# A change to a kernel

A Trainium2 kernel in Tile for eight cores. Each change is traced through the code before it is run; then its result is given, and at the end why.

## The inputs

From the reference program:

~~~python
kernel_name = 'mk_sandwich_d2_jaxref_r4_b7c72c'
~~~

The reference program's inputs, by name, type and shape, before any split over the cores:

~~~text
L0_attn_x: bfloat16 [8, 512, 512]
L0_ffn_factors: bfloat16 [8, 512, 512]
L0_ffn_bias: bfloat16 [512]
L1_attn_norm_scale: bfloat16 [512]
L1_attn_split_scale: bfloat16 [512]
L1_attn_Wq: bfloat16 [512, 512]
L1_attn_Wk: bfloat16 [128, 512]
L1_attn_Wv: bfloat16 [128, 512]
L1_attn_Wo: bfloat16 [512, 512]
L1_ffn_gate_w: bfloat16 [1408, 512]
L1_ffn_up_w: bfloat16 [1408, 512]
L1_ffn_down_w: bfloat16 [512, 1408]
L1_ffn_gate_s: bfloat16 [1408]
L1_ffn_up_s: bfloat16 [1408]
L1_ffn_down_s: bfloat16 [512]
~~~

## The kernel

This version passes the check below.

~~~python
from concourse import bass, mybir
from concourse.masks import make_identity
F32 = mybir.dt.float32
BF = mybir.dt.bfloat16
ACTF = mybir.ActivationFunctionType
OP = mybir.AluOpType
AX = mybir.AxisListType
ALL = ("core_a", "core_b", "hbm")
EPS = 1e-5
NT = 4
D = 512
def input_shard_spec():
    return {
        "L0_attn_x": (ALL, None, None),
        "L0_ffn_factors": (None, ALL, None),
        "L1_attn_Wq": (ALL, None),
        "L1_attn_Wk": (ALL, None),
        "L1_attn_Wv": (ALL, None),
        "L1_attn_Wo": (None, ALL),
        "L1_ffn_gate_w": (ALL, None),
        "L1_ffn_up_w": (ALL, None),
        "L1_ffn_down_w": (None, ALL),
        "L1_ffn_gate_s": (ALL,),
        "L1_ffn_up_s": (ALL,),
    }
def kernel(tc, ins, outs):
    nc = tc.nc
    V, S, G, T = nc.vector, nc.scalar, nc.gpsimd, nc.tensor
    RG = [list(range(8))]
    out = outs[0]
    ins = {k: v[tuple(slice(None) for _ in v.shape)] for k, v in ins.items()}
    sb_cm = tc.tile_pool(name="sb", bufs=1)
    ps_cm = tc.tile_pool(name="ps", bufs=1, space=bass.MemoryType.PSUM)
    with sb_cm as sb, ps_cm as ps:
        def bank(name, tag, bufs):
            return ps.tile([128, 512], F32, name=name, tag=tag, bufs=bufs)
        def sc(name):
            return bank(name, "sc", 2)
        def po_(name):
            return bank(name, "po", 2)
        def acc(name):
            return bank(name, "ff", 3)
        def ch(name):
            return bank(name, "ch", 1)
        def tp(name):
            return ps.tile([128, 4, 128], BF, name=name, tag="ch", bufs=1)
        def ptile(name, shape, dt=F32, bufs=1, tag=None):
            return sb.tile(shape, dt, name=name, tag=tag or name, bufs=bufs)
        S.preload_act_table_set("natural_log_exp_and_others")
        xt = ptile("xt", [128, NT, D], BF)
        for t in range(NT):
            nc.sync.dma_start(out=xt[:, t, :], in_=ins["L0_attn_x"][0, t * 128:(t + 1) * 128, :])
        fac = ptile("fac", [128, 4, D], BF)
        for a in range(4):
            nc.sync.dma_start(out=fac[:, a, :], in_=ins["L0_ffn_factors"][2 * a:2 * a + 2].rearrange("b d e -> (b d) e"))
        vec = ptile("vec", [128, 128], BF)
        aw = ptile("aw", [128, D], BF)
        wo = ptile("wo", [128, 4, 64], BF)
        gn0 = ptile("gn0", [128, D], BF)
        gn1 = ptile("gn1", [128, D], BF)
        un0 = ptile("un0", [128, D], BF)
        un1 = ptile("un1", [128, D], BF)
        dn = ptile("dn", [128, 4, 176], BF)
        bb = ptile("bb", [128, D], BF)
        warm = ptile("warm", [128, D], BF)
        V.memset(warm[:], 0.0)
        ident = ptile("ident", [128, 128], BF)
        make_identity(nc, ident[:])
        epst = ptile("epst", [128, 1])
        V.memset(epst[:], EPS)
        avg = ptile("avg", [128, 128], BF)
        V.memset(avg[:], 1.0 / D)
        G.memset(vec[:], 0.0)
        nhalf = ptile("nhalf", [128, 1])
        G.memset(nhalf[:], -0.5)
        nc.sync.dma_start(out=vec[0:4, :], in_=ins["L1_attn_norm_scale"].rearrange("(a b) -> a b", b=128))
        nc.sync.dma_start(out=vec[4:8, :], in_=ins["L1_attn_split_scale"].rearrange("(a b) -> a b", b=128))
        nc.sync.dma_start(out=aw[0:64, :], in_=ins["L1_attn_Wq"][:, :])
        nc.sync.dma_start(out=aw[64:80, :], in_=ins["L1_attn_Wk"][:, :])
        nc.sync.dma_start(out=aw[80:96, :], in_=ins["L1_attn_Wv"][:, :])
        nc.sync.dma_start(out=vec[8:12, :], in_=ins["L1_ffn_down_s"].rearrange("(a b) -> a b", b=128))
        for i, nm in enumerate(("L1_ffn_gate_s", "L1_ffn_up_s")):
            nc.sync.dma_start(out=vec[12 + 2 * i:13 + 2 * i, :], in_=ins[nm][0:128].unsqueeze(0))
            nc.sync.dma_start(out=vec[13 + 2 * i:14 + 2 * i, 0:48], in_=ins[nm][128:176].unsqueeze(0))
        nc.sync.dma_start(out=bb[:], in_=ins["L0_ffn_bias"].unsqueeze(0).broadcast_to((128, D)))
        nc.sync.dma_start(out=wo[:], in_=ins["L1_attn_Wo"].rearrange("(b p) h -> p b h", p=128))
        nc.sync.dma_start(out=gn0[:], in_=ins["L1_ffn_gate_w"][0:128, :])
        nc.sync.dma_start(out=gn1[0:48, :], in_=ins["L1_ffn_gate_w"][128:176, :])
        nc.sync.dma_start(out=un0[:], in_=ins["L1_ffn_up_w"][0:128, :])
        nc.sync.dma_start(out=un1[0:48, :], in_=ins["L1_ffn_up_w"][128:176, :])
        nc.sync.dma_start(out=dn[:], in_=ins["L1_ffn_down_w"].rearrange("(b p) i -> p b i", p=128))
        F8 = ptile("F8", [128, 4, D], BF)
        A8 = ptile("A8", [128, 8, 4, 96], BF)
        WO8 = ptile("WO8", [128, 4, D], BF)
        GU8 = ptile("GU8", [128, 8, 4, 352], BF)
        D8 = ptile("D8", [128, 8, D], BF)
        DR8 = ptile("DR8", [128, 3, D], BF)
        OB = [ptile(f"OB{t}", [128, 8, D], BF) for t in range(NT)]
        coll = tc.collective(
            replica_groups=RG, sems=10,
            shared_outs=[F8[:], A8[:], WO8[:], GU8[:], D8[:], DR8[:]] + [o[:] for o in OB])
        cc = coll.__enter__()
        def bcast(dst, src, pat, k, sizes=None):
            inc = cc.remote_dma_broadcast_einops(dst, src, remote_sem=cc.sems[k], repeat=pat, sizes=sizes)
            cc.wait_inc(cc.sems[k], inc, acquire=[dst])
        def run(gens):
            live = [[t0, i, g] for i, (t0, g) in enumerate(gens)]
            while live:
                live.sort(key=lambda e: (e[0], e[1]))
                e = live[0]
                try:
                    e[0] += next(e[2])
                except StopIteration:
                    live.remove(e)
        def low(gen, off):
            while True:
                with tc.high_priority(offset=-off):
                    try:
                        d = next(gen)
                    except StopIteration:
                        return
                yield d
        def small(name, w=1, bufs=4):
            return sb.tile([128, w], F32, name=name, tag=name, bufs=bufs)
        def bn(src, name):
            st = sb.tile([128, 6], F32, name="st", tag="st", bufs=4)
            V.bn_stats(st[:], src)
            mv = small("mv_" + name, 2)
            V.bn_aggr(mv[:], st[:])
            return mv
        def pow_rstd(v, scale, name):
            a = small("pa_" + name)
            G.tensor_scalar(a[:], v, scale, EPS, OP.mult, OP.add)
            r = small("pr_" + name)
            G.tensor_tensor(r[:], a[:], nhalf[:], OP.pow)
            return r
        def act_pow(v, scale, bias, p, name):
            a = small("la_" + name)
            S.activation(a[:], v, ACTF.Ln, scale=scale, bias=bias)
            r = small("lr_" + name)
            S.activation(r[:], a[:], ACTF.Exp, scale=p)
            return r
        def center_evac(p, rows, dst, scale):
            tmp = sb.tile([128, D], BF, name="cev", tag="cev", bufs=2)
            sm = small("cevs")
            S.activation(tmp[0:rows, :], p[0:rows, :], ACTF.Copy, scale=scale, accum_out=sm[0:rows, :])
            mn = small("cevm")
            V.tensor_scalar(mn[0:rows, :], sm[0:rows, :], 1.0 / D, None, OP.mult)
            V.tensor_scalar(dst, tmp[0:rows, :], mn[0:rows, :], None, OP.subtract)
        def keep_warm(n, w=512):
            pz = sc("warmp")
            for _ in range(n):
                T.matmul(pz[:, 0:w], lhsT=warm[:, 0:128], rhs=warm[:, 0:w], start=True, stop=True)
        keep_warm(9)
        sel = ptile("sel", [128, 64], BF)
        h = ptile("h", [128, NT, D], BF)
        Sp = [(po_ if i < 2 else acc)(f"S{i}") for i in range(4)]
        hT = ptile("hT", [128, 4, 512], BF)
        m0, r0 = [], []
        def ln0(t):
            V.tensor_scalar(h[:, t, :], xt[:, t, :], m0[t][:, 0:1], r0[t][:], OP.subtract, OP.mult)
            for i in range(4):
                T.matmul(Sp[i][:], lhsT=h[:, t, i * 128:(i + 1) * 128], rhs=h[:, t, :], start=(t == 0), stop=(t == NT - 1))
        for t in range(NT):
            mv = bn(xt[:, t, :], "x")
            m0.append(mv)
            r0.append(act_pow(mv[:, 1:2], 1.0, epst[:], -0.5, "x"))
            if t == 0:
                V.tensor_tensor(sel[:], ident[:, 0:64], ident[:, 64:128], OP.add)
            if t >= 1:
                ln0(t - 1)
        ln0(NT - 1)
        def gen_F():
            pF = sc("pF")
            for a in range(4):
                T.matmul(pF[0:64, :], lhsT=sel[:], rhs=fac[:, a, :], start=(a == 0), stop=(a == 3))
            yield 1.0
            Fm = ptile("Fm", [64, D], BF)
            center_evac(pF, 64, Fm[:], 8.0 ** -0.5)
            bcast(F8[:], Fm[:], "R (k j) e -> S (R j) k e", 0, {"j": 16})
            yield 0.1
        vT = ptile("vT", [128, 16])
        nsT = ptile("nsT", [128, 4])
        Am0 = ptile("Am0", [128, 4, 96], BF)
        Am = ptile("Am", [128, 4, 96], BF)
        WT = ptile("WT", [128, 4, 512], BF)
        V1 = ptile("V1", [128, 4, 2, 65], BF)
        G.memset(V1[:, :, :, 64:65], 1.0)
        AQ = ptile("AQ", [128, 4, 4, 2, 64], BF)
        AK = ptile("AK", [128, 4, 8, 16], BF)
        def hTt(t, eng):
            p = tp("hTp")
            for j in range(4):
                T.transpose(p[:, j, :], h[:, t, j * 128:(j + 1) * 128], ident[:])
            (V.tensor_copy if eng == "v" else S.copy)(hT[:, :, t * 128:(t + 1) * 128], p[:])
        def gen_soft(i):
            nm = small("nmax")
            V.tensor_reduce(nm[:], Sp[i][:], axis=AX.X, op=OP.max, negate=True)
            yield 0.8
            P = sb.tile([128, D], BF, name="P", tag="P", bufs=4)
            Z = small("Z0")
            S.activation(P[:], Sp[i][:], ACTF.Exp, bias=nm[:], accum_out=Z[:])
            yield 0.8
            rz = small("rz0")
            V.reciprocal(rz[:], Z[:])
            dz = sb.tile([128, 128], BF, name="dz", tag="dz", bufs=4)
            V.tensor_scalar(dz[:], ident[:], rz[:], None, OP.mult)
            yield 0.4
            pw = sc("pw")
            for j in range(4):
                T.matmul(pw[:, j * 128:(j + 1) * 128], lhsT=P[:, j * 128:(j + 1) * 128], rhs=dz[:], start=True, stop=True)
            yield 0.6
            (S.copy if i % 2 == 0 else V.tensor_copy)(WT[:, :, i * 128:(i + 1) * 128], pw[:].rearrange("p (j c) -> p j c", j=4))
        def gen_hT():
            for t in range(NT):
                hTt(t, "v")
                yield 1.0
        def gen_A():
            vp = tp("vp")
            T.transpose(vp[:, 0, :], vec[:], ident[:])
            yield 0.4
            V.tensor_copy(vT[:], vp[:, 0, 0:16])
            V.tensor_tensor(nsT[:], vT[:, 0:4], vT[:, 4:8], OP.mult)
            pA = acc("pA")
            pAv = pA[:, 0:384].rearrange("p (k o) -> p k o", k=4)
            for k in range(4):
                T.matmul(pAv[:, k, :], lhsT=aw[0:96, k * 128:(k + 1) * 128], rhs=ident[0:96, 0:96], start=True, stop=True)
            yield 0.8
            V.tensor_tensor(Am0[:], pAv, nsT[:].unsqueeze(2).broadcast_to((128, 4, 96)), OP.mult)
            yield 0.8
            pC = acc("pC")
            for k in range(4):
                T.matmul(pC[:, 0:96], lhsT=avg[:], rhs=Am0[:, k, :], start=(k == 0), stop=(k == 3))
            yield 0.6
            V.tensor_tensor(Am[:], Am0[:], pC[:, 0:96].unsqueeze(1).broadcast_to((128, 4, 96)), OP.subtract)
            bcast(A8[:].rearrange("p r k o -> p r (k o)"), Am[:].rearrange("p k o -> p (k o)"), "R p f -> S p R f", 1)
            yield 0.1
        def gen_bias():
            bs = small("bs")
            S.activation(bb[:], bb[:], ACTF.Copy, accum_out=bs[:])
            bm = small("bm")
            G.tensor_scalar(bm[:], bs[:], 1.0 / D, None, OP.mult)
            G.tensor_scalar(bb[:], bb[:], bm[:], None, OP.subtract)
            yield 0.1
        def gen_AQ():
            for k in range(4):
                G.tensor_copy(AQ[:, k], A8[:, :, k, 0:64].rearrange("p (g m) o -> p m g o", g=2))
                G.tensor_copy(AK[:, k], A8[:, :, k, 64:80])
                yield 0.8
        for i in range(4):
            for _ in gen_soft(i):
                pass
        run([(0, gen_F()), (0.4, gen_hT()), (1.0, gen_A()), (6.0, gen_bias())])
        def gen_wo():
            pW = sc("pW")
            for b in range(4):
                T.matmul(pW[0:64, b * 128:(b + 1) * 128], lhsT=wo[:, b, :], rhs=ident[:], start=True, stop=True)
            yield 0.6
            Wom = ptile("Wom", [64, D], BF)
            center_evac(pW, 64, Wom[:], 1.0)
            bcast(WO8[:], Wom[:], "R (k j) e -> S (R j) k e", 2, {"j": 16})
            yield 0.1
        GR = ptile("GR", [128, 4, 2, 3, 8, 16], BF)
        def gen_gu():
            dg = [ptile(f"dgg{i}", [128, 128], BF) for i in range(4)]
            for i in range(4):
                G.tensor_scalar(dg[i][:], ident[:], vT[:, 12 + i:13 + i], None, OP.mult)
            yield 1.0
            GUm = ptile("GUm", [128, 4, 352], BF)
            for k in range(4):
                pg = sc("pg")
                ks = slice(k * 128, (k + 1) * 128)
                T.matmul(pg[:, 0:128], lhsT=gn0[:, ks], rhs=dg[0][:], start=True, stop=True)
                T.matmul(pg[:, 176:304], lhsT=un0[:, ks], rhs=dg[2][:], start=True, stop=True)
                T.matmul(pg[:, 128:176], lhsT=gn1[0:48, ks], rhs=dg[1][0:48, 0:48], start=True, stop=True)
                T.matmul(pg[:, 304:352], lhsT=un1[0:48, ks], rhs=dg[3][0:48, 0:48], start=True, stop=True)
                yield 0.5
                S.copy(GUm[:, k, :], pg[:, 0:352])
                yield 0.7
            bcast(GU8[:].rearrange("p r k o -> p r (k o)"), GUm[:].rearrange("p k o -> p (k o)"), "R p f -> S p R f", 3)
            yield 0.1
        def gen_d():
            dd = [ptile(f"dds{i}", [128, 128], BF) for i in range(4)]
            for i in range(4):
                G.tensor_scalar(dd[i][:], ident[:], vT[:, 8 + i:9 + i], 0.5, OP.mult, OP.mult)
            yield 1.0
            Dm = ptile("Dm", [128, D], BF)
            Drm = ptile("Drm", [48, D], BF)
            for half, (rows, dst) in enumerate(((128, Dm), (48, Drm))):
                pd = sc("pd")
                for b in range(4):
                    T.matmul(pd[0:rows, b * 128:(b + 1) * 128], lhsT=dn[:, b, half * 128:half * 128 + rows], rhs=dd[b][:], start=True, stop=True)
                yield 0.5
                center_evac(pd, rows, dst[:], 1.0)
                yield 0.7
            bcast(D8[:], Dm[:], "R p f -> S p R f", 4)
            bcast(DR8[:], Drm[:], "R (k j) e -> S (R j) k e", 5, {"j": 16})
            yield 0.1
        def gen_gr():
            for k in range(4):
                for u in range(2):
                    c0 = u * 176 + 128
                    G.tensor_copy(GR[:, k, u], GU8[:, :, k, c0:c0 + 48].rearrange("p r (j c) -> p j r c", j=3))
                    yield 0.5
        x1 = ptile("x1", [128, NT, D], BF)
        x2 = ptile("x2", [128, NT, D], BF)
        hin = ptile("hin", [128, NT, D], BF)
        h2T = ptile("h2T", [128, 4, 512], BF)
        qT = ptile("qT", [128, 4, 512], BF)
        kT = ptile("kT", [128, 512], BF)
        negM, s1 = [None] * NT, [None] * NT
        def ssq(src, bias, name):
            j = sb.tile([128, D], BF, name="junk", tag="junk", bufs=3)
            q = small("ssq_" + name)
            if bias is None:
                S.activation(j[:], src, ACTF.Square, accum_out=q[:])
            else:
                S.activation(j[:], src, ACTF.Square, bias=bias, accum_out=q[:])
            return q
        def transpose4(dst, views, eng):
            p = tp("trp")
            for k in range(4):
                T.transpose(p[:, k, :], views[k], ident[:])
            if eng == "v":
                V.tensor_copy(dst, p[:])
            else:
                S.copy(dst, p[:])
        def perm(ap):
            return ap.rearrange("p (k r j) -> p r k j", k=4, j=16)
        def unperm(ap):
            return ap.rearrange("p (r k j) -> p r k j", k=4, j=16)
        pos, first = {}, {}
        def att(s, tb):
            ss = slice(s * 128, (s + 1) * 128)
            if tb == 0:
                pos[s] = [po_(f"po{g}") for g in range(2)]
            pp = [sc("sT"), sc("sT")]
            for g in range(2):
                lo = g * 64
                T.matmul(pp[g][:], lhsT=kT[lo:lo + 64, tb * 128:(tb + 1) * 128], rhs=qT[lo:lo + 64, :, ss], start=True, stop=True)
            for g in range(2):
                pe = sb.tile([128, 4, 128], BF, name="pe", tag="pe", bufs=6)
                S.activation(pe[:], pp[g][:].rearrange("p (a b) -> p a b", a=4), ACTF.Exp, scale=0.125)
                for m in range(4):
                    im = T.matmul(pos[s][g][:, m * 65:(m + 1) * 65], lhsT=pe[:, m, :], rhs=V1[:, tb, g, :], start=(tb == 0 and m == 0), stop=(tb == 3 and m == 3))
                    if tb == 0 and m == 0:
                        first[s, g] = im
                    elif tb == 0:
                        tc.add_manual_dep(im.ins, first[s, g].ins.name, mybir.DependencyInfo(mybir.DependencyClass.NoSync, mybir.DependencyReason.DATA), reason="bank start")
            yield 0.0
        def att_early(s):
            for tb in range(3):
                for _ in att(s, tb):
                    pass
                yield 3.0
        def phase_a(t):
            ts = slice(t * 128, (t + 1) * 128)
            pc = acc("ctx")
            for j in range(4):
                T.matmul(pc[:], lhsT=hT[:, j, ts], rhs=WT[:, j, :], start=(j == 0), stop=(j == 3))
            yield 1.2
            mv = bn(pc[:], "c")
            yield 0.8
            r = act_pow(mv[:, 1:2], 1.0, epst[:], -0.5, "c")
            yield 0.7
            sh = ptile(f"sh{t}", [128, 1])
            V.tensor_scalar(sh[:], mv[:, 0:1], r[:], -1.0, OP.mult, OP.mult)
            nM = ptile(f"nM{t}", [128, 1])
            V.tensor_tensor(nM[:], sh[:], m0[t][:, 0:1], OP.subtract)
            V.scalar_tensor_tensor(x1[:, t, :], pc[:], r[:], xt[:, t, :], OP.mult, OP.add)
            s1[t] = sh
            negM[t] = nM
            yield 0.8
            q1 = ssq(x1[:, t, :], nM[:], "x1")
            h1T = sb.tile([128, 4, 128], BF, name="h1T", tag="h1T", bufs=2)
            h1 = sb.tile([128, D], BF, name="h1", tag="h1", bufs=2)
            V.tensor_scalar(perm(h1[:]), unperm(x1[:, t, :]), nM[:], None, OP.add)
            yield 0.4
            transpose4(h1T[:], [h1[:, k * 128:(k + 1) * 128] for k in range(4)], "v")
            yield 0.9
            sd = act_pow(q1[:], 1.0 / D, epst[:], 0.5, "s")
            e1 = small("e1")
            G.tensor_scalar(e1[:], q1[:], EPS / D, EPS * EPS, OP.mult, OP.add)
            pf = acc("ffn0")
            for k in range(4):
                T.matmul(pf[:], lhsT=h1T[:, k, :], rhs=F8[:, k, :], start=(k == 0), stop=False)
            yield 0.4
            dv = sb.tile([128, 128], BF, name="dv", tag="dv", bufs=2)
            V.tensor_scalar(dv[:], ident[:], sd[:], None, OP.mult)
            T.matmul(pf[:], lhsT=dv[:], rhs=bb[:], start=False, stop=True)
            yield 0.9
            q = ssq(pf[:], None, "f")
            r = act_pow(q[:], 1.0 / D, e1[:], -0.5, "f")
            yield 1.4
            V.scalar_tensor_tensor(x2[:, t, :], pf[:], r[:], x1[:, t, :], OP.mult, OP.add)
            yield 0.8
            q = ssq(x2[:, t, :], nM[:], "x2")
            ln = small("ln", 2)
            S.activation(ln[:, 0:1], q[:], ACTF.Ln, scale=1.0 / D)
            S.activation(ln[:, 1:2], q[:], ACTF.Ln, scale=1.0 / D, bias=epst[:])
            su = small("su", 2)
            S.activation(su[:], ln[:], ACTF.Exp, scale=0.5)
            yield 1.4
            dn2 = small("dn2", 2)
            V.scalar_tensor_tensor(dn2[:, 0:1], su[:, 1:2], 1e-8, su[:, 0:1], OP.mult, OP.add)
            rc = small("rc", 2)
            V.reciprocal(rc[:, 0:1], dn2[:, 0:1])
            h2 = sb.tile([128, D], BF, name="h2", tag="h2", bufs=2)
            V.tensor_scalar(h2[:], x2[:, t, :], rc[:, 0:1], None, OP.mult)
            S.activation(rc[:, 1:2], ln[:, 1:2], ACTF.Exp, scale=-0.5)
            G.tensor_scalar(hin[:, t, :], x2[:, t, :], nM[:], rc[:, 1:2], OP.add, OP.mult)
            yield 0.6
            transpose4(h2T[:, :, ts], [h2[:, k * 128:(k + 1) * 128] for k in range(4)], "v")
            yield 0.8
            pk = sc("pk")
            for k in range(4):
                T.matmul(pk[:, 0:128], lhsT=AK[:, k].rearrange("p r o -> p (r o)"), rhs=h2T[:, k, ts], start=(k == 0), stop=(k == 3))
            for k in range(4):
                T.matmul(pk[:, 128:256], lhsT=h2T[:, k, ts], rhs=A8[:, :, k, 80:96], start=(k == 0), stop=(k == 3))
            pq = sc("pq")
            for m in range(4):
                for k in range(4):
                    T.matmul(pq[:, m * 128:(m + 1) * 128], lhsT=AQ[:, k, m].rearrange("p g o -> p (g o)"), rhs=h2T[:, k, ts], start=(k == 0), stop=(k == 3))
            yield 0.7
            S.copy(kT[:, ts], pk[:, 0:128])
            S.copy(V1[:, t, :, 0:64], pk[:, 128:256].rearrange("p (g d) -> p g d", g=2))
            yield 0.8
            S.copy(qT[:, :, ts], pq[:].rearrange("p (m s) -> p m s", m=4))
        run([(3.0 * t, phase_a(t)) for t in range(NT)] + [(22.0, att_early(0)), (0.5, gen_AQ()), (1.0, low(gen_wo(), 120)), (3.0, low(gen_gu(), 120)), (9.0, low(gen_d(), 60)), (14.0, low(gen_gr(), 60))])
        zTs, x3ss = [None] * NT, [None] * NT
        def chain(s):
            ss = slice(s * 128, (s + 1) * 128)
            po = pos[s]
            on = sb.tile([128, D], BF, name="on", tag="on", bufs=2)
            for g in range(2):
                pov = po[g][:, 0:260].rearrange("p (m d) -> p m d", m=4)
                rz = small("rz1", 4)
                V.reciprocal(rz[:], pov[:, :, 64])
                V.tensor_tensor(on[:].rearrange("p (k r j) -> p r k j", k=4, j=16)[:, g * 4:(g + 1) * 4], pov[:, :, 0:64].rearrange("p m (k j) -> p m k j", j=16), rz[:].unsqueeze(2).unsqueeze(3).broadcast_to((128, 4, 4, 16)), OP.mult)
            onv = on[:].rearrange("p (k c) -> p k c", k=4)
            yield 1.2
            oT = sb.tile([128, 4, 128], BF, name="oT", tag="oT", bufs=2)
            transpose4(oT[:], [onv[:, k] for k in range(4)], "v")
            yield 0.8
            py = ch("py")
            T.matmul(py[:], lhsT=ident[:], rhs=hin[:, s, :], start=True, stop=False)
            for k in range(4):
                T.matmul(py[:], lhsT=oT[:, k, :], rhs=WO8[:, k, :], start=False, stop=(k == 3))
            yield 1.4
            q = ssq(py[:], None, "y")
            r = pow_rstd(q[:], 1.0 / D, "y")
            yield 1.6
            x3 = sb.tile([128, D], BF, name="x3", tag="x3", bufs=2)
            V.scalar_tensor_tensor(x3[:], py[:], r[:], x2[:, s, :], OP.mult, OP.add)
            yield 0.8
            q = ssq(x3[:], negM[s][:], "x3")
            r = pow_rstd(q[:], 1.0 / D, "x3")
            yield 1.6
            z = sb.tile([128, D], BF, name="z", tag="z", bufs=3)
            V.tensor_scalar(z[:], x3[:], negM[s][:], r[:], OP.add, OP.mult)
            x3s = sb.tile([128, D], BF, name="x3s", tag="x3s", bufs=2)
            x3ss[s] = x3s
            G.tensor_scalar(x3s[:], x3[:], s1[s][:], None, OP.add)
            yield 0.4
            zT = sb.tile([128, 4, 128], BF, name="zT", tag="zT", bufs=3)
            transpose4(zT[:], [z[:, k * 128:(k + 1) * 128] for k in range(4)], "v")
            yield 0.8
            zTs[s] = zT
        def ffn(s):
            ss = slice(s * 128, (s + 1) * 128)
            zT, x3s = zTs[s], x3ss[s]
            hd = sb.tile([128, 11, 128], BF, name="hd", tag="hd", bufs=2)
            for n0 in range(0, 11, 2):
                nn = min(2, 11 - n0)
                w = nn * 128
                pgu = acc("pgu")
                for u in range(2):
                    for n in range(n0, n0 + nn):
                        for k in range(4):
                            if n < 8:
                                lw = GU8[:, n, k, u * 176:u * 176 + 128]
                            else:
                                lw = GR[:, k, u, n - 8].rearrange("p r c -> p (r c)")
                            o = u * 256 + (n - n0) * 128
                            T.matmul(pgu[:, o:o + 128], lhsT=lw, rhs=zT[:, k, :], start=(k == 0), stop=(k == 3))
                th = sb.tile([128, 256], BF, name="th", tag="th", bufs=3)
                S.activation(th[:, 0:w], pgu[:, 0:w], ACTF.Tanh, scale=0.5)
                a = sb.tile([128, 256], BF, name="a", tag="a", bufs=3)
                V.scalar_tensor_tensor(a[:, 0:w], th[:, 0:w], 1.0, pgu[:, 256:256 + w], OP.add, OP.mult)
                V.tensor_tensor(hd[:, n0:n0 + nn, :], pgu[:, 0:w].rearrange("p (n s) -> p n s", s=128), a[:, 0:w].rearrange("p (n s) -> p n s", s=128), OP.mult)
                yield 0.1
            pz = acc("pz")
            for n in range(11):
                T.matmul(pz[:], lhsT=hd[:, n, :], rhs=(D8[:, n, :] if n < 8 else DR8[:, n - 8, :]), start=(n == 0), stop=(n == 10))
            yield 3.0
            q = ssq(pz[:], None, "z")
            r = pow_rstd(q[:], 1.0 / D, "z")
            yield 1.6
            ob = sb.tile([128, D], BF, name="ob", tag="ob", bufs=2)
            V.scalar_tensor_tensor(ob[:], pz[:], r[:], x3s[:], OP.mult, OP.add)
            yield 0.8
            bcast(OB[s][:], ob[:], "R p f -> S p R f", 6 + s)
            nc.sync.dma_start(out=out[:, ss, :].rearrange("r p f -> p r f"), in_=OB[s][:])
        def drain(g):
            for _ in g:
                pass
        drain(att(0, 3))
        drain(chain(0))
        for s in range(NT):
            if s + 1 < NT:
                for tb in range(4):
                    drain(att(s + 1, tb))
                drain(chain(s + 1))
            drain(ffn(s))
        coll.__exit__(None, None, None)
~~~

## The check

Each version is built for the chip and then run in the instruction-level simulator with its race detector on. The run must end, and the outputs must be finite and agree with the reference within bounds. A version can fail by a data race, a semaphore race, a deadlock, NaN or inf, wrong values, a read of memory that it has not written, or a refusal by the build. The simulator fills memory that was never written with NaN and refuses most reads of bytes that still belong to an earlier tile. Tile gives a tile its slot at its first write; tiles of one tag take their slots in the order in which the code first writes them, while other ready work may be reordered; a deadlock over slots is found when the kernel is built. The race detector takes semaphore waits and drains, with what follows from them, as order. Queue order serves between TensorE's matmuls and transposes, except in the row-tile case below; on another engine it does not order a compute instruction's write after an earlier compute instruction's read, whatever the distance. It also counts as data races, when nothing orders them, two engines on one PSUM bank and 32-partition quadrant, reads included; two matmuls from different row tiles of one tiling mode into one bank and quadrant; and two Pool instructions in which different Q7 cores both read or both write the same 16 partitions, the cores being counted from each operand's start partition. A wait on an engine's compute instruction covers its earlier compute instructions. Most reads of SBUF or PSUM bytes last written under another tensor's name are refused, padding included.

## Change 1, to the kernel above

~~~diff
--- before.py
+++ after.py
@@ -34,8 +34,8 @@
     with sb_cm as sb, ps_cm as ps:
         def bank(name, tag, bufs):
             return ps.tile([128, 512], F32, name=name, tag=tag, bufs=bufs)
-        def sc(name):
-            return bank(name, "sc", 2)
+        def sT_(name):
+            return ps.tile([128, 2, 512], F32, name=name, tag="sT", bufs=1)
         def po_(name):
             return bank(name, "po", 2)
         def acc(name):
@@ -148,7 +148,7 @@
             V.tensor_scalar(mn[0:rows, :], sm[0:rows, :], 1.0 / D, None, OP.mult)
             V.tensor_scalar(dst, tmp[0:rows, :], mn[0:rows, :], None, OP.subtract)
         def keep_warm(n, w=512):
-            pz = sc("warmp")
+            pz = po_("warmp")
             for _ in range(n):
                 T.matmul(pz[:, 0:w], lhsT=warm[:, 0:128], rhs=warm[:, 0:w], start=True, stop=True)
         keep_warm(9)
@@ -171,7 +171,7 @@
                 ln0(t - 1)
         ln0(NT - 1)
         def gen_F():
-            pF = sc("pF")
+            pF = po_("pF")
             for a in range(4):
                 T.matmul(pF[0:64, :], lhsT=sel[:], rhs=fac[:, a, :], start=(a == 0), stop=(a == 3))
             yield 1.0
@@ -193,6 +193,7 @@
             for j in range(4):
                 T.transpose(p[:, j, :], h[:, t, j * 128:(j + 1) * 128], ident[:])
             (V.tensor_copy if eng == "v" else S.copy)(hT[:, :, t * 128:(t + 1) * 128], p[:])
+        pws = []
         def gen_soft(i):
             nm = small("nmax")
             V.tensor_reduce(nm[:], Sp[i][:], axis=AX.X, op=OP.max, negate=True)
@@ -206,11 +207,13 @@
             dz = sb.tile([128, 128], BF, name="dz", tag="dz", bufs=4)
             V.tensor_scalar(dz[:], ident[:], rz[:], None, OP.mult)
             yield 0.4
-            pw = sc("pw")
+            if i == 0:
+                pws.append(sT_("pw01"))
+            pw = pws[0][:, i, :] if i < 2 else acc("pw")[:]
             for j in range(4):
                 T.matmul(pw[:, j * 128:(j + 1) * 128], lhsT=P[:, j * 128:(j + 1) * 128], rhs=dz[:], start=True, stop=True)
             yield 0.6
-            (S.copy if i % 2 == 0 else V.tensor_copy)(WT[:, :, i * 128:(i + 1) * 128], pw[:].rearrange("p (j c) -> p j c", j=4))
+            (S.copy if i % 2 == 0 else V.tensor_copy)(WT[:, :, i * 128:(i + 1) * 128], pw.rearrange("p (j c) -> p j c", j=4))
         def gen_hT():
             for t in range(NT):
                 hTt(t, "v")
@@ -221,14 +224,14 @@
             yield 0.4
             V.tensor_copy(vT[:], vp[:, 0, 0:16])
             V.tensor_tensor(nsT[:], vT[:, 0:4], vT[:, 4:8], OP.mult)
-            pA = acc("pA")
+            pA = ch("pA")
             pAv = pA[:, 0:384].rearrange("p (k o) -> p k o", k=4)
             for k in range(4):
                 T.matmul(pAv[:, k, :], lhsT=aw[0:96, k * 128:(k + 1) * 128], rhs=ident[0:96, 0:96], start=True, stop=True)
             yield 0.8
             V.tensor_tensor(Am0[:], pAv, nsT[:].unsqueeze(2).broadcast_to((128, 4, 96)), OP.mult)
             yield 0.8
-            pC = acc("pC")
+            pC = ch("pC")
             for k in range(4):
                 T.matmul(pC[:, 0:96], lhsT=avg[:], rhs=Am0[:, k, :], start=(k == 0), stop=(k == 3))
             yield 0.6
@@ -252,7 +255,7 @@
                 pass
         run([(0, gen_F()), (0.4, gen_hT()), (1.0, gen_A()), (6.0, gen_bias())])
         def gen_wo():
-            pW = sc("pW")
+            pW = po_("pW")
             for b in range(4):
                 T.matmul(pW[0:64, b * 128:(b + 1) * 128], lhsT=wo[:, b, :], rhs=ident[:], start=True, stop=True)
             yield 0.6
@@ -268,7 +271,7 @@
             yield 1.0
             GUm = ptile("GUm", [128, 4, 352], BF)
             for k in range(4):
-                pg = sc("pg")
+                pg = po_("pg")
                 ks = slice(k * 128, (k + 1) * 128)
                 T.matmul(pg[:, 0:128], lhsT=gn0[:, ks], rhs=dg[0][:], start=True, stop=True)
                 T.matmul(pg[:, 176:304], lhsT=un0[:, ks], rhs=dg[2][:], start=True, stop=True)
@@ -287,7 +290,7 @@
             Dm = ptile("Dm", [128, D], BF)
             Drm = ptile("Drm", [48, D], BF)
             for half, (rows, dst) in enumerate(((128, Dm), (48, Drm))):
-                pd = sc("pd")
+                pd = po_("pd")
                 for b in range(4):
                     T.matmul(pd[0:rows, b * 128:(b + 1) * 128], lhsT=dn[:, b, half * 128:half * 128 + rows], rhs=dd[b][:], start=True, stop=True)
                 yield 0.5
@@ -334,15 +337,15 @@
             ss = slice(s * 128, (s + 1) * 128)
             if tb == 0:
                 pos[s] = [po_(f"po{g}") for g in range(2)]
-            pp = [sc("sT"), sc("sT")]
+            pp = sT_("sT")
             for g in range(2):
                 lo = g * 64
-                T.matmul(pp[g][:], lhsT=kT[lo:lo + 64, tb * 128:(tb + 1) * 128], rhs=qT[lo:lo + 64, :, ss], start=True, stop=True)
+                T.matmul(pp[:, g, :], lhsT=kT[lo:lo + 64, tb * 128:(tb + 1) * 128], rhs=qT[lo:lo + 64, :, ss], start=True, stop=True)
+            pe = sb.tile([128, 2, 4, 128], BF, name="pe", tag="pe", bufs=4)
+            S.activation(pe[:].rearrange("p g m s -> p g (m s)"), pp[:], ACTF.Exp, scale=0.125)
             for g in range(2):
-                pe = sb.tile([128, 4, 128], BF, name="pe", tag="pe", bufs=6)
-                S.activation(pe[:], pp[g][:].rearrange("p (a b) -> p a b", a=4), ACTF.Exp, scale=0.125)
                 for m in range(4):
-                    im = T.matmul(pos[s][g][:, m * 65:(m + 1) * 65], lhsT=pe[:, m, :], rhs=V1[:, tb, g, :], start=(tb == 0 and m == 0), stop=(tb == 3 and m == 3))
+                    im = T.matmul(pos[s][g][:, m * 65:(m + 1) * 65], lhsT=pe[:, g, m, :], rhs=V1[:, tb, g, :], start=(tb == 0 and m == 0), stop=(tb == 3 and m == 3))
                     if tb == 0 and m == 0:
                         first[s, g] = im
                     elif tb == 0:
@@ -412,21 +415,19 @@
             yield 0.6
             transpose4(h2T[:, :, ts], [h2[:, k * 128:(k + 1) * 128] for k in range(4)], "v")
             yield 0.8
-            pk = sc("pk")
+            pkq = sT_("pkq")
+            pk, pq = pkq[:, 0, :], pkq[:, 1, :]
             for k in range(4):
                 T.matmul(pk[:, 0:128], lhsT=AK[:, k].rearrange("p r o -> p (r o)"), rhs=h2T[:, k, ts], start=(k == 0), stop=(k == 3))
             for k in range(4):
                 T.matmul(pk[:, 128:256], lhsT=h2T[:, k, ts], rhs=A8[:, :, k, 80:96], start=(k == 0), stop=(k == 3))
-            pq = sc("pq")
             for m in range(4):
                 for k in range(4):
                     T.matmul(pq[:, m * 128:(m + 1) * 128], lhsT=AQ[:, k, m].rearrange("p g o -> p (g o)"), rhs=h2T[:, k, ts], start=(k == 0), stop=(k == 3))
-            yield 0.7
             S.copy(kT[:, ts], pk[:, 0:128])
             S.copy(V1[:, t, :, 0:64], pk[:, 128:256].rearrange("p (g d) -> p g d", g=2))
-            yield 0.8
             S.copy(qT[:, :, ts], pq[:].rearrange("p (m s) -> p m s", m=4))
-        run([(3.0 * t, phase_a(t)) for t in range(NT)] + [(22.0, att_early(0)), (0.5, gen_AQ()), (1.0, low(gen_wo(), 120)), (3.0, low(gen_gu(), 120)), (9.0, low(gen_d(), 60)), (14.0, low(gen_gr(), 60))])
+        run([(3.0 * t, phase_a(t)) for t in range(NT)] + [(12.5, att_early(0)), (0.5, gen_AQ()), (1.0, low(gen_wo(), 120)), (3.0, low(gen_gu(), 120)), (9.0, low(gen_d(), 60)), (14.0, low(gen_gr(), 60))])
         zTs, x3ss = [None] * NT, [None] * NT
         def chain(s):
             ss = slice(s * 128, (s + 1) * 128)
~~~

### Trace

1. The hunks, in order.
 - Tag "sc" (2 one-bank slots) goes. Tag "sT" arrives: [128, 2, 512] F32, bufs=1.
 - `warmp` and `pF` move to tag "po".
 - `gen_soft`: `pw` for i=0,1 becomes the halves of one sT tile `pw01`; for i=2,3 it is an "ff" tile.
 - `pA` and `pC` move from "ff" to "ch" (1 slot).
 - `pW`, `pg` and `pd` move to "po".
 - `att`: one sT tile, one Exp over both halves, `pe` [128, 2, 4, 128] with bufs=4.
 - `phase_a`: `pk` and `pq` are halves of `pkq`; two yields go.
 - `att_early` starts at 12.5 in place of 22.0.

2. PSUM space. One sT tile is 2*512*4 = 4096 bytes, or two 2 KiB banks. The sum is sT 2 + po 2 + ff 3 + ch 1 = 8 banks, all there are. Every old `sc(` call (warmp, pF, pw, pW, pg, pd, sT, pk, pq) is replaced, so no undefined name remains.

3. SBUF space. `pe` grows from 6*1024 to 4*2048 bytes, and the total is close enough to add up.
 - Through `avg`, with the two [128,1] constants at 32 bytes: 18112. F8, A8, WO8, GU8, D8, DR8 and OB add 80896, giving 99008.
 - From sel, h, hT, cev, Fm, vT, nsT, Am0, Am, WT, V1 (1056 padded), AQ, AK, P and dz: 127424.
 - Wom, GR, dgg, GUm, dds, Dm and Drm: 141504. x1, x2, hin, h2T, qT, kT and junk: 166080.
 - pe 8192: 174272. sh and nM, h1T, h1, dv and h2: 181184. on, oT, x3, z, x3s, zT, hd, th, a and ob: 206272.
 - 36 small tags * 4 slots * 32 bytes = 4608, giving 210880.
 The Trainium skill's SBUF page leaves 224 KiB − 16 KiB, about 208 KiB, so about 2 KB remains. It fits, narrowly.

4. Does `att_early` at 12.5 read kT, V1 or qT before `phase_a` writes them in code order? The `phase_a` delays are 1.2, .8, .7, .8, .4, .9, .4, .9, 1.4, .8, 1.4, .6, .8, summing to 11.1. The part that writes `kT[:, ts]`, `V1[:, t...]` and `qT[:, :, ts]` now runs whole at 3t+11.1: 11.1, 14.1, 17.1, 20.1. `att_early` yields 3.0, so tb=0,1,2 run at 12.5, 15.5, 18.5. Each follows its block by 1.4. s=0 needs only qT block 0. With the two old yields in place the copies would have ended at 12.6, after 12.5; `-            yield 0.7` and `-            yield 0.8` are what make the new start legal.

5. Does anything ask for a "po" slot between 12.5, when po0 and po1 take both, and `chain(0)`, which frees them? `gen_wo` allocates at 1.0. `gen_gu` allocates pg at 4.0, 5.2, 6.4 and 7.6 and ends at 8.8. `gen_d` allocates pd at 10.0 and 11.2, evacuates at 10.5 and 11.7, and broadcasts at 12.4. `gen_gr` at 14.0 uses no PSUM. All "po" users are therefore written and read in code before 12.5. Low priority may delay them, and po0 then waits for the second-last user, but pg and pd need only weights, vT and earlier evacuations, never attention. There is no cycle.

6. Earlier on "po": warmp, S0, S1, pF. S1 waits for warmp's last matmul. pF follows all `gen_soft` calls, where S0 was read by the reduce and the Exp. Later, pos[1] is written after `drain(chain(0))` has read pos[0]. Clear.

7. "ff" in the softmax: S2, S3, pw2, then pw3 on a fourth request with three slots. pw3 waits for S2, whose reduce and Exp belong to `gen_soft(2)`, run to its end before `gen_soft(3)`. The ctx and ffn0 order afterwards is unchanged.

8. "ch" has one slot and now also carries pA and pC. The `run` order is: hTp0 (0.4), vp written (1.0), hTp1 (1.4, lower index), vp read and pA written (1.4), pA read (2.2), hTp2 (2.4), pC written (3.0), hTp3 (3.4), pC read (3.6). Could hTp3 and the pC read block each other? hTp3's first transpose needs pC's release. The read `V.tensor_tensor(Am[:], Am0[:], pC...` needs only pC and Am0, so it is ready work that may be placed before hTp3's copy on Vector, even though it is written later. The same holds for hTp1 and the vp read. The chain vp, hTp1, pA, hTp2, pC, hTp3 is linear with no back edge.

9. The sT slot order is pw01, pkq0, sT, pkq1, sT, pkq2, sT, pkq3, then attention. Each `pkq` and `pp` is written and fully consumed within one generator step. For pw01, both halves are written and copied within `gen_soft(0)` and `gen_soft(1)`. The i=1 matmuls use bank 1 while the Scalar copy reads bank 0, which are different banks. No wait here depends on a later sT tile.

10. Row tiles: the score matmuls have lhsT at partitions 0 and 64, hence two row tiles, and may overlap. `pp[:, 0, :]` is one whole bank and `pp[:, 1, :]` the next, so they never share a bank. On reuse of the slot, each bank again gets the same row tile, and an Exp or a copy lies between.

11. The one Exp reads 1024 fp32 over two banks. The Trainium skill's advanced-details page says a single instruction may read multiple PSUM banks, and its ScalarE page allows 4K free elements in PSUM. Output and input are both [128, 2, 512], and all 1024 columns were written by the two 512-wide matmuls. Each matmul stays in one bank.

12. Values: `pe[:, g, m, :]` is head g, slot m, the same columns the old per-g tile held. In the po banks, start is still only at tb=0, m=0, with the manual dependency for m=1..3; later tb overlap the same columns. In pkq, the pk groups close before others open in bank 0, and pq's four groups in bank 1 run one after another. A start clears bits, not finished data. The copies read only columns 0:256 of pk, which are written.

13. Broadcast calls, their semaphores and their code order are as before: 0 and 1, WO8 at 1.6, GU8 at 8.8, D8 and DR8 at 12.4. No semaphore is reused.

14. Weighing: no fault was followed to a failure. The riskiest new access is the early read of kT and V1 at 12.5, closed by `phase_a` ending at 11.1+3t, and the po slots, closed by `gen_d` finishing at 12.4. What remains is the narrow SBUF margin and the single "ch" slot under reordering. The forecast is that the version will pass.

Verdict before the run: it passes the check (chance of passing: 87 in 100).

### Result

The version passed the check.

## Why change 1 passed

A near version deadlocked:

~~~text
concourse.bass_interp.DeadlockException: Deadlock detected!
Tile sT_701 (needed by I-702, InstMatmult from kernel.py::343) is waiting for a slot of tag 'sT' (without tag= or offset=, a tile's tag is its name) of pool 'ps' (bufs=1); all of that tag's slots are held by pkq_628.
If the tiles on a line above must be live at the same time, raise bufs= for their tag or give some of them another tag.
Core 0, ins I-703, InstMatmult from kernel.py::343 deadlocked waiting for instruction I-702, InstMatmult from kernel.py::343 to start in instruction I-703
[cut]
~~~

From that version to this one:

~~~diff
--- before.py
+++ after.py
@@ -425,8 +425,6 @@
                 for k in range(4):
                     T.matmul(pq[:, m * 128:(m + 1) * 128], lhsT=AQ[:, k, m].rearrange("p g o -> p (g o)"), rhs=h2T[:, k, ts], start=(k == 0), stop=(k == 3))
-            yield 0.7
             S.copy(kT[:, ts], pk[:, 0:128])
             S.copy(V1[:, t, :, 0:64], pk[:, 128:256].rearrange("p (g d) -> p g d", g=2))
-            yield 0.8
             S.copy(qT[:, :, ts], pq[:].rearrange("p (m s) -> p m s", m=4))
         run([(3.0 * t, phase_a(t)) for t in range(NT)] + [(12.5, att_early(0)), (0.5, gen_AQ()), (1.0, low(gen_wo(), 120)), (3.0, low(gen_gu(), 120)), (9.0, low(gen_d(), 60)), (14.0, low(gen_gr(), 60))])
~~~

The easiest place to break was the single `sT` slot shared by `pkq` and the score tile. The rule: by the check's text, tiles of one tag take slots in the order the code first writes them; and Tile frees a slot only when every access of its holder is done.

In the near version the `pkq` matmuls of `phase_a(0)` run at 11.1 (the thirteen delays sum to that). The old yields put the kT and V1 copies at 11.8 and the qT copy at 12.6. `att_early(0)` starts at 12.5, so `pp = sT_("sT")` and its matmul reading `qT[lo:lo + 64, :, ss]` are written before `S.copy(qT[:, :, ts], ...)`. The score matmul needs the slot, which is held until that copy has read `pkq`. The copy writes what the matmul reads, so as a later write it most likely waits for the matmul: a cycle. The message names `sT_701` waiting for a slot held by `pkq_628`; that this is block 0's `pkq` is likely.

Removing `yield 0.7` and `yield 0.8` puts matmuls and all three copies in one generator step, at 11.1, 14.1, 17.1 and 20.1; the first three steps come before the score steps at 12.5, 15.5 and 18.5 in turn, and the fourth after all of them. Each holder is then consumed, and qT written, before the next `sT` tile is requested.

On a chip. No chip run of this version is shown, and a pass in the simulator leaves that open.

The trace in hindsight. Step 4 decided it: the copies at 3t+11.1 against scores at 12.5, and "with the two old yields in place the copies would have ended at 12.6, after 12.5". Step 9 adds the one-slot order.

Step 10 is false in "each bank again gets the same row tile": after a score tile at 12.5, 15.5 or 18.5 the slot goes to `pkq`, whose matmuls contract over all 128 partitions. The step's other clause, a read between, still closes it.

The SBUF total of 210880 bytes recounts correctly, as do the times in steps 5 and 8. The pass settles the doubts about the narrow SBUF margin and the "ch" slot under reordering, for the build and the simulator only.

To carry over. When interleaved generators share a one-slot tag, add up their delays and check that every read of the holder that would have to wait for the next user's work, and every buffer the next user reads, is written in code before that next user's first write; a yield between the producer's matmuls and its evacuation can let the consumer in.
